# A change to a kernel

A Trainium2 kernel in raw Bass. Each change is traced through the code before it is run; then its result is given, and at the end why.

## The inputs

From the reference program:

~~~python
kernel_name = 'mk_adaln_ffn_d1_seqx_r4_e15d12'
~~~

The reference program's inputs, by name, type and shape:

~~~text
x: float32 [64, 64, 1024]
cond_128: float32 [64, 128]
L0_cond_W0: float32 [128, 128]
L0_cond_b0: float32 [128]
L0_cond_W1: float32 [128, 128]
L0_cond_b1: float32 [128]
L0_cond_W2: float32 [128, 8]
L0_cond_b2: float32 [8]
L0_cond_weight: float32 [8, 64, 64, 1]
L0_cond_bias_k: float32 [8, 64]
L0_ffn_W: float32 [1024, 1024]
L0_ffn_b: float32 [1024]
L0_ffn_A: float32 [64, 1024]
L0_ffn_B: float32 [1024, 64]
L0_ffn_gate_w: float32 [4, 1024]
L0_ffn_gate_b: float32 [4]
~~~

## The kernel

This version passes the check below. Parts that the changes do not touch are left out, as marked.

~~~python
from contextlib import ExitStack
import concourse.bass as bass
from concourse import mybir
F32 = mybir.dt.float32
F32R = mybir.dt.float32r
ALU = mybir.AluOpType
ACT = mybir.ActivationFunctionType
AX_X = mybir.AxisListType.X
P = 128
BANK = 512
RANKS = (8, 16, 32, 64)
A11, A12, A22, S1, S2, S3, S4, A21 = range(8)
XL_PLACE = {S2: 0, S3: 1, S4: 2, S1: 3, A11: 4, A12: 5, A22: 6}
B11, B21, B22, T1, T3, T2, T4, B12 = range(8)
R11, R12, R22, R21 = range(4)
RAW_OF = {B11: R11, B12: R12, B22: R22, B21: R21}
T_OF = {R11: T1, R12: T3, R22: T2, R21: T4}
Z11, Z22, Z12, Z21 = range(1, 5)
PIECES = 8
P1, P6, P2, P5, P7, P3, P4 = range(1, 8)
MADE = {Z12: 1, Z22: 2, Z11: 3, Z21: 4}
SU2, SV, S22, S12, S21 = range(1, 6)
# ... lines 23 to 26 left out
def adaln_ffn(nc, x, xt, layer0, layer12, b2, kernels, kernel_rows, bias_k, w0, w1, b, bt, gate_b, out):
    NB, C, H = x.shape
# ... lines 29 to 33 left out
    T = NB * C // P
    PAIRS = T // 2
    KH = H // P // 2
    RE = R + E
    HALF = (O + RE) // 2
    W = (w0.shape[4], w1.shape[4])
    HB = KH * P
    ROW_BH, ROW_BL, ROW_GH, ROW_GL, ROWS = 64, 65, 66, 68, 69
    SUM_TILE, SUM_ROWS = 3, 32
    FIRST = 2
    EARLY = 2
    HALVES, GROUPS = 2, 4
    K_ROWS = HALVES * GROUPS * K
    KHALF = C * C // HALVES
    KCH = KHALF // BANK
    KC = K * C * C // P
    assert P == 2 * C and HID == P and NB == C and PAIRS == 16 and KH == 4 and KCH == 4 and K_ROWS == C
    assert sum(W) == HALF and W[0] % 2 == W[1] % 2 == 0 and HALF + W[1] + W[0] - RE == O
# ... lines 52 to 57 stand in the diff
            return ctx.enter_context(nc.sbuf_tensor(name, shape, dt))
        def sem(name):
            return ctx.enter_context(nc.semaphore(name))
# ... lines 61 to 67 left out
        at_sums = at_wl[1] + 7 * block_bytes[1]
        sum_bytes = (W[1] * 4 + 31) // 32 * 32
        arena_bytes = at_sums + 3 * sum_bytes
        arena = sb("arena", [P, arena_bytes // 4])
        def place(name, shape, dt, offset):
            return nc.alloc_sbuf_tensor_at(name, shape, dt, offset=base + offset)
# ... lines 74 to 83 left out
        bt_raw = place("bt_raw", [P, O], F32, at_xh + S2 * x_bytes + block_bytes[1])
        k_rows = place("k_rows", [P, KHALF], F32R, at_wh[1] + T1 * block_bytes[1])
# ... lines 86 to 92 stand in the diff
        assert 2 * x_bytes <= block_bytes[0] and block_bytes[1] + O * 4 <= 6 * x_bytes
        assert KHALF * 4 <= 2 * block_bytes[1] and KC <= W[1]
        xin = sb("xin", [P, 4, H])
# ... lines 96 to 103 stand in the diff
        b_raw, b_h, b_l = (csx[b_rows, n * P:(n + 1) * P] for n in range(3))
# ... lines 105 to 111 left out
        bias = sb("bias", [P, 2, RE])
# ... lines 113 to 120 stand in the diff
        u = sb("u", [P, 2, RE])
# ... lines 122 to 124 left out
        ut_hl = sb("ut_hl", [P, 2 * P], F32R)
        ut_h1 = sb("ut_h1", [P, 2 * P], F32R)
# ... lines 127 to 138 left out
        attt = sb("attt", [K, 2, T])
# ... lines 140 to 146 left out
        g_aggw = nc.dram_tensor("g_aggw", [NB, C, C], F32, kind="Internal").ap()
        p_p = ctx.enter_context(nc.psum_tensor("p_p", [P, 4, BANK], F32))
        p_o = ctx.enter_context(nc.psum_tensor("p_o", [P, 4, BANK], F32))
        pa, pb, pc, pd = (p_p[:, n, :] for n in range(4))
# ... lines 151 to 154 left out
        ps_attt = ps_cond[0:K, 0:NB]
        ps_aggb = ps_cond[:, NB:NB + T]
        ps_attp = ps_cond[:, P:P + EARLY * K]
# ... lines 158 to 165 stand in the diff
                {Z11: slice(0, W[1]), Z21: slice(0, W[1]), Z12: slice(HALF, HALF + W[1]), Z22: slice(HALF, HALF + W[1])}]
        SUM_BLOCKS = ((1, (B11, B21)), (0, (B11, B21)), (1, (B12, B22)), (0, (B12, B22)))
        SUM_COLS = (COLS[1][Z11], COLS[0][Z11], COLS[1][Z12], COLS[0][Z12])
        U0 = W[0] - RE
        s_ident = sem("s_ident")
        s_clear = sem("s_clear")
# ... lines 172 to 182 left out
        s_raw_first_in = sem("s_raw_first_in")
# ... lines 184 to 189 stand in the diff
        s_sm = sem("s_sm")
# ... lines 191 to 194 left out
        s_attt = sem("s_attt")
# ... lines 196 to 200 left out
        s_k_rows = sem("s_k_rows")
# ... lines 202 to 208 stand in the diff
        s_wh = sem("s_wh")
        s_wl = sem("s_wl")
        s_tsum = [sem(f"s_tsum{r}") for r in range(2)]
# ... lines 212 to 219 left out
        s_cs_lo = sem("s_cs_lo")
        s_cs_u = sem("s_cs_u")
        s_colsum = sem("s_colsum")
        s_b_hi = sem("s_b_hi")
        s_b_lo = sem("s_b_lo")
        s_b_stored = sem("s_b_stored")
# ... lines 226 to 233 stand in the diff
        s_ah = sem("s_ah")
# ... lines 235 to 237 left out
        s_sl = sem("s_sl")
# ... lines 239 to 246 stand in the diff
        s_chain = sem("s_chain")
# ... lines 248 to 250 left out
        s_lora = sem("s_lora")
        s_y = sem("s_y")
        CHAIN = 3
        block = ctx.enter_context(nc.Block())
        def count(i, j, per, plus):
            return i * (2 * per) + (j * per + plus)
        def is_pair(i, j, n):
            return isinstance(i, int) and 2 * i + j == n
        def termwise(p, r):
            return p == 0 or (r == 0 and p <= TERMWISE)
        def early(i, j, r):
            return isinstance(i, int) and termwise(2 * i + j, r)
        def rounds_before(i, j, r, short, long):
            if isinstance(i, int):
                return sum(short if termwise(p, q) else long
                           for p in range(2 * i + j + 1) for q in range(2) if p < 2 * i + j or q < r)
            off = sum(short if termwise(p, q) else long for p in range(4) for q in range(2)) - 8 * long
            return count(i, j, 2 * long, off + r * long)
        def product(i, j, r, n):
            return rounds_before(i, j, r, 4, 7) + n
        def total(i, j, r, n):
# ... lines 272 to 281 stand in the diff
            return 2 if n == A22 and not early(i, j, 0) else 1
# ... lines 283 to 300 left out
        def _(sp):
# ... lines 302 to 340 left out
            def sum_rows(n):
                cols, src = SUM_COLS[n], slice(n * SUM_ROWS, n * SUM_ROWS + 1)
                wide, done = slice(0, cols.stop - cols.start), s_rows[SUM_BLOCKS[n][0]]
                for row in (ROW_GH, ROW_GL):
# ... lines 345 to 352 stand in the diff
                    row = (h * GROUPS + g) * K
# ... lines 354 to 372 left out
            for n in range(KCH):
                sp.wait_ge(s_aggw_ev, n + 1)
                for h in range(HALVES):
                    at = h * KHALF + n * BANK
# ... lines 377 to 379 left out
            mixing_weights(0, 1)
# ... lines 381 to 387 stand in the diff
                    sp.wait_ge(s_al, a_count(i, j, A22))
# ... lines 389 to 394 left out
                if not last:
                    mixing_weights(i, j + 1)
# ... lines 397 to 402 stand in the diff
            for r in range(2):
# ... lines 404 to 413 stand in the diff
# ... lines 414 to 420 left out
# ... lines 421 to 432 stand in the diff
                nc.gpsimd.tensor_tensor(bias[:, :, :], colsum[:, :].unsqueeze(1).broadcast_to([P, 2, RE]),
                                        aggb[:, i * 2 + j, :].unsqueeze(2).broadcast_to([P, 2, RE]),
                                        ALU.mult).then_inc(s_bias_u, 1)
                pool.wait_ge(s_bias_u, count(i, j, 1, 1))
# ... lines 437 to 450 left out
        def _(act):
# ... lines 452 to 466 left out
            def column_sums():
                act.wait_ge(s_cs_mm, 1)
                u_row = slice(SUM_TILE * SUM_ROWS, SUM_TILE * SUM_ROWS + 1)
                nc.scalar.activation(cs_u, ps_sums[u_row, U0:W[0]], ACT.Copy).then_inc(s_cs_u, 1)
                nc.scalar.activation(cs_h.bitcast(F32R), ps_sums, ACT.Copy).then_inc(s_cs_hi, 1)
# ... lines 472 to 474 left out
            def a_hi(i, j, n):
# ... lines 476 to 486 left out
                nc.scalar.activation(dst, raw[:, t, h * HB:(h + 1) * HB], ACT.Copy).then_inc(s_ah, a_step(i, j, n))
            def s_hi(i, j, n):
                act.wait_ge(s_ssum, s_count(i, j, {S1: 1, S2: 2, S3: 3, S4: 4}[n]))
# ... lines 490 to 515 stand in the diff
                    act.wait_ge(s_sum, total(i, j, r, 0))
                nc.scalar.activation(su[:, 0:W[r]], pa[:, 0:W[r]], ACT.Copy).then_inc(s_snap, 1)
            def u_transposed(i, j):
                act.wait_ge(s_ut, count(i, j, 1, 1))
                if not is_pair(i, j, 0):
                    act.wait_ge(s_lora, count(i, j, PIECES, 0))
                src = (pa if is_pair(i, j, 0) else pb)[:, 0:2 * P]
# ... lines 523 to 543 left out
            nc.scalar.activation(xh[:, A22, :], raw[:, 1, HB:H], ACT.Copy).then_inc(s_x1h, 1)
            w_hi(4)
# ... lines 546 to 565 stand in the diff
# ... lines 566 to 568 left out
# ... lines 569 to 576 stand in the diff
            mixing_evict(1)
# ... lines 578 to 613 stand in the diff
                    s_hi(i, j, S4)
# ... lines 615 to 621 stand in the diff
                if not last:
# ... lines 623 to 638 stand in the diff
# ... lines 639 to 646 left out
            def t_sum(r, n, first, second):
                for h in range(2):
                    ks = slice(2 * h, 2 * h + 2)
                    nc.vector.tensor_tensor(w_raw[r][:, n, ks, :], w_raw[r][:, first, ks, :], w_raw[r][:, second, ks, :],
                                            ALU.subtract).then_inc(s_tsum[r], 1)
            def t_lo(r, n):
                dve.wait_ge(s_tsum[r], {R11: 6, R12: 4, R22: 8, R21: 8}[n])
                for h in range(2):
                    ks = slice(2 * h, 2 * h + 2)
                    dve.wait_ge(s_th[r], 2 * T_LOWS[r].index(n) + h + 1)
                    nc.vector.tensor_tensor(wl[r][:, T_OF[n], ks, :], w_raw[r][:, n, ks, :],
                                            wh[r][:, T_OF[n], ks, :].bitcast(F32), ALU.subtract).then_inc(s_tl[r], 1)
            def column_sums():
                dve.wait_ge(s_cs_hi, 1)
                nc.vector.tensor_tensor(cs_l.bitcast(F32R), ps_sums, cs_h, ALU.subtract).then_inc(s_cs_lo, 1)
            def a_lo(i, j, n):
                t, h = (0 if n in (A11, A12) else 1), (0 if n in (A11, A21) else 1)
                dve.wait_ge(s_ah, a_count(i, j, n) - 4)
                hi, lo = (a21h[:, :], a21l[:, :]) if n == A21 else (xh[:, n, :], xl[:, XL_PLACE[n], :])
                nc.vector.tensor_tensor(lo, raw[:, t, h * HB:(h + 1) * HB], hi.bitcast(F32),
                                        ALU.subtract).then_inc(s_al, a_step(i, j, n))
# ... lines 668 to 680 left out
            def s_lo(i, j, n):
                dve.wait_ge(s_ssum, s_count(i, j, {S1: 2, S2: 4, S3: 3, S4: 4}[n]))
                dve.wait_ge(s_sh, s_count(i, j, S_ORDER.index(n) + 1))
                nc.vector.tensor_tensor(xl[:, XL_PLACE[n], :], s_raw[:, XL_PLACE[n], :], xh[:, n, :].bitcast(F32),
                                        ALU.subtract).then_inc(s_sl, 1)
            def mixing_weights(t):
                if t >= 1:
                    dve.wait_ge(s_aggw, t)
# ... lines 689 to 718 stand in the diff
                cols = COLS[r][n]
                dve.wait_ge(s_lora, piece(i, j, r, n))
                dve.wait_ge(s_x_in[slot], i * 16 + 16 * (j // 2 + 1))
                nc.vector.tensor_tensor(xin[:, slot, cols], p_o[:, OBANK[n], 0:cols.stop - cols.start],
                                        xin[:, slot, cols], ALU.add).then_inc(s_y, 1)
# ... lines 724 to 730 stand in the diff
                    dve.wait_ge(s_ut, count(i, j, 1, 0))
                nc.vector.tensor_copy(usplit[:, :, 0, :].bitcast(F32R), u[:, :, 0:R])
                for e in range(E):
                    last = nc.vector.reduce_max(pmax[:, :, e:e + 1], u[:, :, R:R + e + 1], AX_X)
# ... lines 735 to 803 left out
            for h in range(HALVES):
# ... lines 805 to 814 stand in the diff
# ... lines 815 to 817 left out
            nc.vector.tensor_tensor(aggbt_l[:, :], ps_aggbt, aggbt_h[:, :].bitcast(F32), ALU.subtract).then_inc(s_aggbt, 1)
            dve.wait_ge(s_attp, 1)
            dve.wait_ge(s_kern_in, 16 * 2)
# ... lines 821 to 833 stand in the diff
            nc.vector.tensor_tensor(b_l.bitcast(F32R), b_raw, b_h, ALU.subtract).then_inc(s_b_lo, 1)
            w_lo(12)
            column_sums()
# ... lines 837 to 849 stand in the diff
            a_lo(0, 1, A11)
            for n in (Z11, Z22, Z12, Z21):
                residual(0, 0, 0, n)
            a_lo(0, 1, A12)
# ... lines 854 to 861 stand in the diff
                one = is_pair(i, j, 1)
# ... lines 863 to 967 stand in the diff
        def _(pe):
            def term(o, n, r, w, kk, start, stop, passes=range(3)):
                cols = slice(kk * P, (kk + 1) * P)
                a_hi, a_lo = (a21h[:, cols], a21l[:, cols]) if n == A21 else (xh[:, n, cols], xl[:, XL_PLACE[n], cols])
                hi, lo = w_hi_place(r, w)[:, kk, :], w_lo_place(r, w)[:, kk, :]
                for p in passes:
                    a, m = ((a_hi, hi), (a_lo, hi), (a_hi, lo))[p]
# ... lines 975 to 995 stand in the diff
                for t in range(2):
# ... lines 997 to 1012 stand in the diff
                                     ones_r[:, :].unsqueeze(1).broadcast_to([P, BANK // P, P]), start=True, stop=True)
            pe.wait_ge(s_clear, 1)
# ... lines 1015 to 1101 left out
            first_unit(0, 0, 0, 2)
# ... lines 1103 to 1162 stand in the diff
                def low_difference(n):
                    if first:
# ... lines 1165 to 1185 stand in the diff
                low_difference(R11)
                end(unit(pc, S1, r, T1, True, True))
                if r == 1:
                    pe.wait_ge(s_sum, total(i, j, r, SU2))
                    transpose_u(i, j)
# ... lines 1191 to 1215 stand in the diff
# ... lines 1216 to 1218 left out
# ... lines 1219 to 1236 stand in the diff
# ... lines 1237 to 1239 left out
    shape = inputs["x"].shape
    tiles, chunks = shape[0] * shape[1] // P, shape[2] // P
# ... lines 1242 to 1244 left out
# ... lines 1245 to 1252 stand in the diff
# ... lines 1253 to 1272 left out
~~~

## The check

Each version is built for the chip and then run in the instruction-level simulator with its race detector on. The run must end, and the outputs must be finite and agree with the reference within bounds. A version can fail by a data race, a semaphore race, a deadlock, NaN or inf, wrong values, a read of memory that it has not written, or a refusal by the build. The simulator fills memory that was never written with NaN and refuses most reads of bytes that still belong to an earlier tile.

## Change 1, to the kernel above

~~~diff
--- before.py
+++ after.py
@@ -52,6 +52,7 @@
     assert len(RANKS) == E and RANKS[-1] == R == C and 2 * T <= P
     x_t = x.rearrange("(t b) c h -> t (b c) h", b=2)
     out_t = out.rearrange("(t b) c h -> t (b c) h", b=2)
+    out_b = out.rearrange("(t b) c h -> t b c h", b=2)
     w_in = (w0, w1)
     with ExitStack() as ctx:
         def sb(name, shape, dt=F32):
@@ -86,7 +87,6 @@
         aggw_all = place("aggw_all", [P, KHALF], F32, at_wh[1] + T1 * block_bytes[1])
         su = place("su", [P, W[1]], F32, at_sums)
         sv = place("sv", [P, W[1]], F32, at_sums + sum_bytes)
-        sx = place("sx", [P, W[1]], F32, at_sums + 2 * sum_bytes)
         kern_s = place("kern_s", [P, KC], F32, at_sums)
         kern_h = place("kern_h", [P, KC], F32R, at_sums + KC * 4)
         kern_l = place("kern_l", [P, KC], F32R, at_sums + 2 * KC * 4)
@@ -96,8 +96,7 @@
         raw = sb("raw", [P, 2, H])
         bt_h = sb("bt_h", [P, O], F32R)
         bt_l = sb("bt_l", [P, O], F32R)
-        zh = sb("zh", [P, 2, W[1]], F32R)
-        zl = sb("zl", [P, 2, W[1]], F32R)
+        z = sb("z", [P, 4, W[1]])
         ident = sb("ident", [P, P])
         csx = sb("csx", [P, O])
         b_rows = slice(96, 96 + O // P)
@@ -113,8 +112,7 @@
         kern = sb("kern", [P, C, K])
         attp = sb("attp", [P, EARLY, K])
         prod = sb("prod", [P, C, K])
-        aggw = sb("aggw", [P, 2, C])
-        bd = sb("bd", [P, 2, 2, P], F32R)
+        aggw = sb("aggw", [P, 2, 2, C])
         att_hl = sb("att_hl", [NB, K_ROWS])
         att_rows = sb("att_rows", [P, HALVES * NB], F32R)
         gbias = sb("gbias", [P, RE])
@@ -158,8 +156,8 @@
         ps_rows = ps_cond[0:K_ROWS, 2 * P:2 * P + NB]
         ps_aggbt = ps_cond[0:T, 3 * P:4 * P]
         ps_aggw = [(pb, pa)[n % 2] for n in range(KCH)]
-        ps_sums = p_o[:, 3, 0:W[1]]
-        ps_sum_u = pc[:, 0:RE]
+        ps_sums = pc[:, 0:W[1]]
+        ps_sum_u = pd[:, 0:RE]
         TILE = {Z11: 0, Z22: 1, Z12: 0, Z21: 1}
         OBANK = {Z11: 0, Z12: 1, Z22: 2, Z21: 3}
         COLS = [{Z11: slice(W[1], HALF), Z21: slice(W[1], HALF), Z12: slice(HALF + W[1], O), Z22: slice(HALF + W[1], O)},
@@ -184,6 +182,7 @@
         s_raw_rest_in = sem("s_raw_rest_in")
         s_raw_a21_in = sem("s_raw_a21_in")
         s_stored = [sem(f"s_stored{i}") for i in range(4)]
+        s_stored_half = [sem(f"s_stored_half{i}") for i in range(2)]
         s_cond_mm = sem("s_cond_mm")
         s_rows_mm = sem("s_rows_mm")
         s_gelu = sem("s_gelu")
@@ -202,7 +201,7 @@
         s_aggw_mm = sem("s_aggw_mm")
         s_aggw_ev = sem("s_aggw_ev")
         s_aggw_stored = sem("s_aggw_stored")
-        s_aggw_in = sem("s_aggw_in")
+        s_aggw_in = [sem(f"s_aggw_in{i}") for i in range(2)]
         s_prod = sem("s_prod")
         s_aggw = sem("s_aggw")
         s_w0h = sem("s_w0h")
@@ -226,8 +225,6 @@
         s_brow_in = sem("s_brow_in")
         s_bt_hi = sem("s_bt_hi")
         s_bt_lo = sem("s_bt_lo")
-        s_bdh = sem("s_bdh")
-        s_bdl = sem("s_bdl")
         s_x_first = sem("s_x_first")
         s_x0h = sem("s_x0h")
         s_x1h = sem("s_x1h")
@@ -239,8 +236,7 @@
         s_z = sem("s_z")
         s_snap = sem("s_snap")
         s_sum = sem("s_sum")
-        s_zh = sem("s_zh")
-        s_zl = sem("s_zl")
+        s_zev = sem("s_zev")
         s_mix = sem("s_mix")
         s_bias_u = sem("s_bias_u")
         s_ubias = sem("s_ubias")
@@ -272,10 +268,10 @@
             return rounds_before(i, j, r, 0, 5) + n
         def piece(i, j, r, n):
             return count(i, j, PIECES, 4 * r + n)
-        def made(i, j, r, n):
-            return piece(i, j, r, MADE[n] if is_pair(i, j, 0) and r == 0 else n)
-        def z_place(i, j, r, n):
-            return (made(0, 0, 0, n) if is_pair(i, j, 0) and r == 0 else n) % 2 ^ 1
+        def evicted(i, j, r, n):
+            return rounds_before(i, j, r, 4, 1) + (MADE[n] if is_pair(i, j, 0) and r == 0 else n)
+        def events(i, j, r):
+            return count(i, j, 2, r + 1)
         def a_count(i, j, n):
             return count(i, j, 4, {A11: 1, A12: 2, A21: 3, A22: 4}[n])
         def a_step(i, j, n):
@@ -345,8 +341,9 @@
                     sp.dma_start(bt_l[row:row + 1, cols].bitcast(F32), cs_h[src, wide]).then_inc(done, 16)
                 sp.dma_start(bt_l[ROW_GH + 1:ROW_GH + 2, cols].bitcast(F32), cs_l[src, wide]).then_inc(done, 16)
             def mixing_weights(i, j):
-                sp.wait_ge(s_bdl, count(i, j, 2, 0))
-                sp.dma_start(aggw[:, :, :], g_aggw_pair[i * 2 + j]).then_inc(s_aggw_in, 16)
+                if not is_pair(i, j, 1):
+                    sp.wait_ge(s_mix, events(i, j - 2, 1))
+                sp.dma_start(aggw[:, j % 2, :, :], g_aggw_pair[i * 2 + j]).then_inc(s_aggw_in[j % 2], 16)
             sp.wait_ge(s_k_stored, 16 * 2)
             for h in range(HALVES):
                 for g, n in enumerate((0, 1, 0, 0)):
@@ -381,7 +378,12 @@
             def store(i, j, t):
                 slot = 2 * (j % 2) + t
                 sp.wait_ge(s_y, piece(i, j, 1, (Z12, Z21)[t]))
-                sp.dma_start(out_t[i * 4 + (2 * j + t)], xin[:, slot, :]).then_inc(s_stored[slot], 16)
+                if t == 0:
+                    sp.dma_start(out_t[i * 4 + 2 * j], xin[:, slot, :]).then_inc(s_stored[slot], 16)
+                else:
+                    tile = i * 4 + (2 * j + 1)
+                    sp.dma_start(out_b[tile][1], xin[0:C, slot, :]).then_inc(s_stored[slot], 16)
+                    sp.dma_start(out_b[tile][0], xin[C:P, slot, :]).then_inc(s_stored_half[slot // 2], 16)
             def step(i, j):
                 last = is_pair(i, j, PAIRS - 1)
                 if not last:
@@ -397,6 +399,8 @@
                     for t in range(2):
                         slot = 2 * ((j + 1) % 2) + t
                         sp.wait_ge(s_stored[slot], i * 16 + 16 * ((j - 1) // 2 + 1))
+                        if t == 1:
+                            sp.wait_ge(s_stored_half[slot // 2], i * 16 + 16 * ((j - 1) // 2 + 1))
                         sp.dma_start(xin[:, slot, :], x_t[i * 4 + (2 * (j + 1) + t)]).then_inc(s_x_in[slot], 16)
             run(sp, step)
             end = (PAIRS // 2 - 1, 1)
@@ -404,10 +408,17 @@
                 for n in (Z11, Z22, Z12, Z21):
                     slot, cols = 2 + TILE[n], COLS[r][n]
                     sp.wait_ge(s_y, piece(*end, r, n))
-                    sp.dma_start(out_t[T - 2 + TILE[n]][:, cols], xin[:, slot, cols]).then_inc(s_stored[slot], 16)
+                    if TILE[n] == 0:
+                        sp.dma_start(out_t[T - 2][:, cols], xin[:, slot, cols]).then_inc(s_stored[slot], 16)
+                    else:
+                        sp.dma_start(out_b[T - 1][1][:, cols], xin[0:C, slot, cols]).then_inc(s_stored[slot], 16)
+                        if (r, n) != (1, Z21):
+                            sp.dma_start(out_b[T - 1][0][:, cols], xin[C:P, slot, cols]).then_inc(s_stored_half[1], 16)
             for slot in range(2):
                 sp.wait_ge(s_stored[slot], 16 * PAIRS // 2)
                 sp.wait_ge(s_stored[2 + slot], 16 * (PAIRS // 2 + 3))
+            sp.wait_ge(s_stored_half[0], 16 * PAIRS // 2)
+            sp.wait_ge(s_stored_half[1], 16 * (PAIRS // 2 + 3))
         @block.gpsimd
         def _(pool):
             nc.gpsimd.memset(ones_r[:, :].bitcast(F32), 1.0).then_inc(s_clear, 1)
@@ -421,12 +432,11 @@
             nc.gpsimd.memset(gbias[:, :], 0.0).then_inc(s_clear, 1)
             nc.gpsimd.memset(att_hl[:, :], 0.0).then_inc(s_clear, 1)
             nc.gpsimd.memset(att_rows[:, :].bitcast(F32), 0.0).then_inc(s_clear, 1)
-            nc.gpsimd.memset(bd[:, :, :, :].bitcast(F32), 0.0).then_inc(s_clear, 1)
+            pool.wait_ge(s_clear, 4)
+            nc.gpsimd.memset(ut_h1[ROW_BH:ROW_GH, :].bitcast(F32), 1.0).then_inc(s_clear, 1)
             pool.wait_ge(s_clear, 5)
-            nc.gpsimd.memset(ut_h1[ROW_BH:ROW_GH, :].bitcast(F32), 1.0).then_inc(s_clear, 1)
+            nc.gpsimd.memset(k_rows[K_ROWS:P, :].bitcast(F32), 0.0).then_inc(s_clear, 1)
             pool.wait_ge(s_clear, 6)
-            nc.gpsimd.memset(k_rows[K_ROWS:P, :].bitcast(F32), 0.0).then_inc(s_clear, 1)
-            pool.wait_ge(s_clear, 7)
             def u_bias(i, j):
                 if not is_pair(i, j, 0):
                     pool.wait_ge(s_ubias, count(i, j, 1, 0))
@@ -490,26 +500,12 @@
                 if not is_pair(i, j, 1):
                     act.wait_ge(s_z, product(i, j - 1, 1, {S1: P5, S2: P6, S3: P7, S4: P3}[n]))
                 nc.scalar.activation(xh[:, n, :], s_raw[:, XL_PLACE[n], :], ACT.Copy).then_inc(s_sh, 1)
-            def bd_hi(i, j, t):
-                if is_pair(i, j, 0):
-                    act.wait_ge(s_aggw, t + 1)
-                else:
-                    act.wait_ge(s_aggw_in, count(i, j, 16, 0))
-                if not is_pair(i, j, 0):
-                    act.wait_ge(s_mix, piece(i, j - 1, 1, (Z12, Z21)[t]))
-                nc.scalar.activation(bd[0:C, t, 0, 0:C], aggw[0:C, t, :], ACT.Copy)
-                nc.scalar.activation(bd[C:P, t, 0, C:P], aggw[C:P, t, :], ACT.Copy).then_inc(s_bdh, 1)
-            def z_hi(i, j, r, n):
-                if early(i, j, r) or n == Z11:
-                    act.wait_ge(s_z, product(i, j, r, made(0, 0, 0, n) if is_pair(i, j, 0) and r == 0
-                                             else n if early(i, j, r) else P2))
-                    src = {Z11: pa, Z22: pb, Z12: pc, Z21: pd}[n][:, 0:W[r]]
-                else:
-                    act.wait_ge(s_sum, total(i, j, r, {Z22: S22, Z12: S12, Z21: S21}[n]))
-                    src = {Z22: sv, Z12: sx, Z21: sv}[n][:, 0:W[r]]
-                if not (is_pair(i, j, 0) and r == 0 and MADE[n] <= 2):
-                    act.wait_ge(s_mix, made(i, j, r, n) - 2)
-                nc.scalar.activation(zh[:, z_place(i, j, r, n), 0:W[r]], src, ACT.Copy).then_inc(s_zh, 1)
+            def z_evict(i, j, r, n):
+                act.wait_ge(s_z, product(i, j, r, MADE[n] if is_pair(i, j, 0) and r == 0 else n if early(i, j, r) else P2))
+                if not (is_pair(i, j, 0) and r == 0):
+                    act.wait_ge(s_mix, events(i, j, r - 1))
+                src = {Z11: pa, Z22: pb, Z12: pc, Z21: pd}[n][:, 0:W[r]]
+                nc.scalar.activation(z[:, n - 1, 0:W[r]], src, ACT.Copy).then_inc(s_zev, 1)
             def snapshot(i, j, r):
                 act.wait_ge(s_z, product(i, j, r, P1))
                 if not is_pair(i, j, 1):
@@ -546,20 +542,17 @@
             w_hi(5)
             act.wait_ge(s_kern_s_in, 16)
             nc.scalar.activation(kern_h[:, :], kern_s[:, :], ACT.Copy).then_inc(s_kern_hl, 1)
-            z_hi(0, 0, 0, Z12)
+            z_evict(0, 0, 0, Z12)
             w_hi(6)
             w_hi(7)
-            z_hi(0, 0, 0, Z22)
+            z_evict(0, 0, 0, Z22)
             w_hi(8)
             w_hi(9)
-            act.wait_ge(s_clear, 5)
-            bd_hi(0, 0, 0)
             w_hi(10)
-            bd_hi(0, 0, 1)
             w_hi(11)
-            z_hi(0, 0, 0, Z11)
-            z_hi(0, 0, 0, Z21)
+            z_evict(0, 0, 0, Z11)
             w_hi(12)
+            z_evict(0, 0, 0, Z21)
             w_hi(13)
             act.wait_ge(s_brow_in, 16)
             nc.scalar.activation(b_h.bitcast(F32R), b_raw, ACT.Copy).then_inc(s_b_hi, 1)
@@ -569,8 +562,8 @@
             nc.scalar.activation(bt_h[:, :], bt_raw[:, :], ACT.Copy).then_inc(s_bt_hi, 1)
             column_sums()
             column_sums_of_u()
-            z_hi(0, 0, 1, Z11)
-            z_hi(0, 0, 1, Z22)
+            z_evict(0, 0, 1, Z11)
+            z_evict(0, 0, 1, Z22)
             u_transposed(0, 0)
             a_hi(0, 1, A11)
             mixing_evict(0)
@@ -578,36 +571,36 @@
             mixing_evict(2)
             mixing_evict(3)
             a_hi(0, 1, A12)
-            z_hi(0, 0, 1, Z12)
+            z_evict(0, 0, 1, Z12)
             def step(i, j):
                 last = is_pair(i, j, PAIRS - 1)
                 one = is_pair(i, j, 1)
                 two = is_pair(i, j, TERMWISE)
+                if one:
+                    z_evict(i, j - 1, 1, Z21)
                 if early(i, j, 0):
                     a_hi(i, j, A21)
                 a_hi(i, j, A22)
-                z_hi(i, j - 1, 1, Z21)
-                if not early(i, j, 0):
-                    snapshot(i, j, 0)
                 if one:
                     t_hi(1, R22)
-                bd_hi(i, j, 0)
-                if not one:
+                else:
+                    if not two:
+                        snapshot(i, j, 0)
                     s_hi(i, j, S1)
                     s_hi(i, j, S3)
-                bd_hi(i, j, 1)
-                if not one:
                     s_hi(i, j, S4)
-                z_hi(i, j, 0, Z11)
+                z_evict(i, j, 0, Z11)
                 if one:
                     act.wait_ge(s_aggw_stored, 16 * HALVES * KCH)
                     t_hi(1, R11)
                     s_hi(i, j, S2)
-                z_hi(i, j, 0, Z22)
+                if early(i, j, 0):
+                    z_evict(i, j, 0, Z22)
                 if one:
                     s_hi(i, j, S1)
                     t_hi(1, R12)
-                z_hi(i, j, 0, Z12)
+                if early(i, j, 0):
+                    z_evict(i, j, 0, Z12)
                 if one:
                     s_hi(i, j, S3)
                     t_hi(1, R21)
@@ -615,7 +608,8 @@
                 if two:
                     t_hi(0, R22)
                     t_hi(0, R12)
-                z_hi(i, j, 0, Z21)
+                if early(i, j, 0):
+                    z_evict(i, j, 0, Z21)
                 if two:
                     t_hi(0, R21)
                 snapshot(i, j, 1)
@@ -623,16 +617,15 @@
                     a_hi(i, j + 1, A11)
                 if two:
                     t_hi(0, R11)
-                z_hi(i, j, 1, Z11)
+                z_evict(i, j, 1, Z11)
                 if not last:
                     a_hi(i, j + 1, A12)
                 u_transposed(i, j)
-                z_hi(i, j, 1, Z22)
                 if not last:
                     s_hi(i, j + 1, S2)
-                z_hi(i, j, 1, Z12)
             run(act, step)
-            z_hi(PAIRS // 2 - 1, 1, 1, Z21)
+            act.wait_ge(s_y, piece(PAIRS // 2 - 1, 1, 1, Z21))
+            act.dma_start(out_b[T - 1][0][:, COLS[1][Z21]], xin[C:P, 3, COLS[1][Z21]]).then_inc(s_stored_half[1], 16)
         @block.vector
         def _(dve):
             def w_lo(m):
@@ -689,30 +682,17 @@
                 nc.vector.tensor_tensor(prod[:, :, :], kern[:, :, :],
                                         attp[:, t, :].unsqueeze(1).broadcast_to([P, C, K]), ALU.mult).then_inc(s_prod, 1)
                 dve.wait_ge(s_prod, t + 1)
-                nc.vector.reduce_sum(aggw[:, t, :], prod[:, :, :], AX_X).then_inc(s_aggw, 1)
-            def bd_lo(i, j, t):
-                dve.wait_ge(s_bdh, count(i, j, 2, t + 1))
-                for h in (slice(0, C), slice(C, P)):
-                    last = nc.vector.tensor_tensor(bd[h, t, 1, h], aggw[h, t, :], bd[h, t, 0, h].bitcast(F32),
-                                                   ALU.subtract)
-                last.then_inc(s_bdl, 1)
-            def z_lo(i, j, r, n):
-                dve.wait_ge(s_zh, made(i, j, r, n))
-                if early(i, j, r) or n == Z11:
-                    src = {Z11: pa, Z22: pb, Z12: pc, Z21: pd}[n]
-                else:
-                    src = {Z22: sv, Z12: sx, Z21: sv}[n]
-                at = z_place(i, j, r, n)
-                nc.vector.tensor_tensor(zl[:, at, 0:W[r]], src[:, 0:W[r]], zh[:, at, 0:W[r]].bitcast(F32),
-                                        ALU.subtract).then_inc(s_zl, 1)
+                nc.vector.reduce_sum(aggw[:, 0, t, :], prod[:, :, :], AX_X).then_inc(s_aggw, 1)
             def add(i, j, r, n):
                 dve.wait_ge(s_z, product(i, j, r, {SU2: P6, SV: P5, S22: P7, S12: P3, S21: P4}[n]))
                 if n == SU2:
                     dve.wait_ge(s_snap, rounds_before(i, j, r, 0, 1) + 1)
                 else:
                     dve.wait_ge(s_sum, total(i, j, r, n - 1))
-                to, of, bank = {SU2: (su, su, pb), SV: (sv, su, pc), S22: (sv, sv, pd),
-                                S12: (sx, su, pc), S21: (sv, su, pd)}[n]
+                if n in (S22, S12, S21):
+                    dve.wait_ge(s_mix, events(i, j, r - 1))
+                to, of, bank = {SU2: (su, su, pb), SV: (sv, su, pc), S22: (z[:, Z22 - 1, :], sv, pd),
+                                S12: (z[:, Z12 - 1, :], su, pc), S21: (z[:, Z21 - 1, :], su, pd)}[n]
                 nc.vector.tensor_tensor(to[:, 0:W[r]], bank[:, 0:W[r]], of[:, 0:W[r]], ALU.add).then_inc(s_sum, 1)
             def residual(i, j, r, n):
                 slot = 2 * (j % 2) + TILE[n]
@@ -724,7 +704,7 @@
             def route(i, j):
                 done = count(i, j, CHAIN, 0)
                 dve.wait_ge(s_ubias, count(i, j, 1, 1))
-                dve.wait_ge(s_mix, max(made(0, 0, 0, n) for n in (Z22, Z12)) if is_pair(i, j, 0) else piece(i, j, 0, Z12))
+                dve.wait_ge(s_mix, events(i, j, 0))
                 nc.vector.tensor_tensor(u[:, :, :], p_o[:, 1:3, U0:W[0]], ubias[:, :, :], ALU.add).then_inc(s_chain, 1)
                 dve.wait_ge(s_chain, done + 1)
                 if not is_pair(i, j, 0):
@@ -805,10 +785,13 @@
                 rows = slice(h * GROUPS * K, (h + 1) * GROUPS * K)
                 last = nc.vector.tensor_copy(att_rows[rows, h * NB:(h + 1) * NB], ps_rows[rows, :])
             last.then_inc(s_att_rows, 1)
-            nc.vector.tensor_copy(attt[:, :, :], ps_attt.rearrange("k (t d) -> k d t", d=2)).then_inc(s_attt, 1)
+            att_to = attt[:, :, :].rearrange("k d (p t) -> k d t p", t=2)
+            att_of = ps_attt.rearrange("k (p t d) -> k d t p", t=2, d=2)
+            nc.vector.tensor_copy(att_to[:, :, 0, :], att_of[:, :, 0, :])
+            nc.vector.tensor_copy(att_to[:, 0, 1, :], att_of[:, 1, 1, :])
+            nc.vector.tensor_copy(att_to[:, 1, 1, :], att_of[:, 0, 1, :]).then_inc(s_attt, 1)
             dve.wait_ge(s_kern_hl, 1)
             nc.vector.tensor_tensor(kern_l[:, :], kern_s[:, :], kern_h[:, :].bitcast(F32), ALU.subtract).then_inc(s_kern_hl, 1)
-            z_lo(0, 0, 0, Z12)
             w_lo(6)
             dve.wait_ge(s_cond_mm, 4)
             nc.vector.tensor_copy(attp[:, :, :].rearrange("p t k -> p (t k)"), ps_attp).then_inc(s_attp, 1)
@@ -821,13 +804,8 @@
             w_lo(7)
             mixing_weights(0)
             mixing_weights(1)
-            bd_lo(0, 0, 0)
-            z_lo(0, 0, 0, Z22)
-            bd_lo(0, 0, 1)
             w_lo(8)
-            z_lo(0, 0, 0, Z11)
             w_lo(9)
-            z_lo(0, 0, 0, Z21)
             w_lo(10)
             w_lo(11)
             dve.wait_ge(s_b_hi, 1)
@@ -837,13 +815,11 @@
             for m in range(13, 16):
                 w_lo(m)
             route(0, 0)
-            z_lo(0, 0, 1, Z11)
             dve.wait_ge(s_bt_hi, 1)
             nc.vector.tensor_tensor(bt_l[0:R, :], bt_raw[0:R, :], bt_h[0:R, :].bitcast(F32),
                                     ALU.subtract).then_inc(s_bt_lo, 1)
             dve.wait_ge(s_wl, 16)
             t_sum(1, R11, R12, R11)
-            z_lo(0, 0, 1, Z22)
             t_sum(1, R12, R22, R12)
             dve.wait_ge(s_tsum[1], 4)
             t_sum(1, R22, R22, R11)
@@ -854,8 +830,6 @@
             dve.wait_ge(s_tsum[1], 6)
             t_sum(1, R21, R21, R22)
             x_sum(0, 1, S1)
-            residual(0, 0, 1, Z11)
-            z_lo(0, 0, 1, Z12)
             x_sum(0, 1, S2)
             def step(i, j):
                 last = is_pair(i, j, PAIRS - 1)
@@ -863,105 +837,72 @@
                 two = is_pair(i, j, TERMWISE)
                 if not one:
                     add(i, j - 1, 1, S21)
-                residual(i, j - 1, 1, Z22)
                 if early(i, j, 0):
                     a_lo(i, j, A21)
-                z_lo(i, j - 1, 1, Z21)
                 a_lo(i, j, A22)
                 if one:
                     x_sum(i, j, S3)
                     x_sum(i, j, S4)
-                    residual(i, j - 1, 1, Z12)
                     t_lo(1, R22)
-                    residual(i, j - 1, 1, Z21)
-                bd_lo(i, j, 0)
-                if not one:
-                    residual(i, j - 1, 1, Z12)
-                if not early(i, j, 0):
-                    add(i, j, 0, SU2)
-                if not one and not two:
+                else:
                     s_lo(i, j, S1)
-                if two:
-                    t_sum(0, R11, R12, R11)
-                bd_lo(i, j, 1)
-                if two:
-                    z_lo(i, j, 0, Z11)
-                if not one:
-                    residual(i, j - 1, 1, Z21)
-                if two:
-                    t_sum(0, R12, R22, R12)
-                elif not one:
-                    s_lo(i, j, S3)
-                if not two:
-                    z_lo(i, j, 0, Z11)
+                for n in (Z11, Z22, Z12, Z21):
+                    residual(i, j - 1, 1, n)
                 if one:
                     t_lo(1, R11)
                     s_lo(i, j, S2)
-                elif two:
-                    dve.wait_ge(s_tsum[0], 4)
-                    t_sum(0, R22, R22, R11)
-                else:
-                    s_lo(i, j, S4)
-                if not early(i, j, 0):
-                    add(i, j, 0, SV)
-                    add(i, j, 0, S22)
-                z_lo(i, j, 0, Z22)
-                if two:
-                    dve.wait_ge(s_tsum[0], 6)
-                    t_sum(0, R21, R21, R22)
-                if one:
                     s_lo(i, j, S1)
                     t_lo(1, R12)
-                if not early(i, j, 0):
-                    add(i, j, 0, S12)
-                z_lo(i, j, 0, Z12)
-                if two:
-                    s_lo(i, j, S1)
-                    t_lo(0, R22)
-                    t_lo(0, R12)
-                    s_lo(i, j, S3)
-                if one:
                     s_lo(i, j, S3)
                     t_lo(1, R21)
                     s_lo(i, j, S4)
-                if not early(i, j, 0):
-                    add(i, j, 0, S21)
-                z_lo(i, j, 0, Z21)
+                elif two:
+                    t_sum(0, R11, R12, R11)
+                    t_sum(0, R12, R22, R12)
+                    dve.wait_ge(s_tsum[0], 4)
+                    t_sum(0, R22, R22, R11)
+                    s_lo(i, j, S3)
+                    dve.wait_ge(s_tsum[0], 6)
+                    t_sum(0, R21, R21, R22)
+                    s_lo(i, j, S4)
+                    t_lo(0, R22)
+                    t_lo(0, R12)
+                else:
+                    add(i, j, 0, SU2)
+                    s_lo(i, j, S3)
+                    s_lo(i, j, S4)
+                    for n in (SV, S22, S12, S21):
+                        add(i, j, 0, n)
+                if not last:
+                    a_lo(i, j + 1, A11)
                 route(i, j)
                 add(i, j, 1, SU2)
                 if two:
                     t_lo(0, R21)
-                    s_lo(i, j, S4)
                     t_lo(0, R11)
-                if not last:
-                    a_lo(i, j + 1, A11)
-                z_lo(i, j, 1, Z11)
                 if not last:
                     a_lo(i, j + 1, A12)
                 add(i, j, 1, SV)
                 if not last:
                     x_sum(i, j + 1, S1)
+                    x_sum(i, j + 1, S2)
                 add(i, j, 1, S22)
                 residual(i, j, 0, Z11)
-                z_lo(i, j, 1, Z22)
+                residual(i, j, 0, Z22)
                 if not last:
-                    x_sum(i, j + 1, S2)
                     x_sum(i, j + 1, S3)
-                residual(i, j, 0, Z22)
-                add(i, j, 1, S12)
                 residual(i, j, 0, Z12)
                 residual(i, j, 0, Z21)
-                z_lo(i, j, 1, Z12)
+                add(i, j, 1, S12)
                 if not last:
                     x_sum(i, j + 1, S4)
-                residual(i, j, 1, Z11)
-                if not last:
                     s_lo(i, j + 1, S2)
+                else:
+                    residual(i, j, 1, Z11)
+                    residual(i, j, 1, Z22)
             run(dve, step)
             end = (PAIRS // 2 - 1, 1)
             add(*end, 1, S21)
-            residual(*end, 1, Z22)
-            z_lo(*end, 1, Z21)
             residual(*end, 1, Z12)
             residual(*end, 1, Z21)
         @block.tensor
@@ -975,21 +916,39 @@
                     last = nc.tensor.matmul(o[:, 0:W[r]], a, m, start=start and p == 0, stop=stop and p == 2,
                                             skip_group_check=True)
                 return last
-            def unit(o, n, r, w, opens, closes):
-                for kk in range(KH):
-                    done = term(o, n, r, w, kk, opens and kk == 0, closes and kk == KH - 1)
-                return done
-            def mix(i, j, r, n):
-                t, at = TILE[n], z_place(i, j, r, n)
-                pe.wait_ge(s_zl, made(i, j, r, n))
-                if r == 0 and n in ((Z12, Z22) if is_pair(i, j, 0) else (Z11, Z22)):
-                    pe.wait_ge(s_bdl, count(i, j, 2, t + 1))
+            def unit(o, n, r, w, opens, closes, waits=None):
+                for kk in range(KH - 1):
+                    term(o, n, r, w, kk, opens and kk == 0, False)
+                if waits is None:
+                    return term(o, n, r, w, KH - 1, False, closes)
+                term(o, n, r, w, KH - 1, False, False, (0, 1))
+                waits()
+                return term(o, n, r, w, KH - 1, False, closes, (2,))
+            def mix(i, j, r, pieces, start=True):
+                for d in range(2):
+                    batch = slice(d * C, (d + 1) * C)
+                    for n in pieces:
+                        t = TILE[n]
+                        rows = slice((d ^ t) * C, ((d ^ t) + 1) * C)
+                        last = nc.tensor.matmul(p_o[rows, OBANK[n], 0:W[r]], aggw[batch, j % 2, t, :], z[batch, n - 1, 0:W[r]],
+                                                start=start, stop=True, skip_group_check=True)
+                        if not start and d == 1:
+                            last.then_inc(s_lora, 1)
+                return last
+            def mix_waits(i, j, r):
+                pe.wait_ge(s_zev, evicted(i, j, r, Z21 if early(i, j, r) else Z11))
+                if not early(i, j, r):
+                    pe.wait_ge(s_sum, total(i, j, r, S21))
+                if r == 0:
+                    if is_pair(i, j, 0):
+                        pe.wait_ge(s_aggw, 2)
+                    else:
+                        pe.wait_ge(s_aggw_in[j % 2], i * 16 + 16 * ((j + 1) // 2))
                 if not (is_pair(i, j, 0) and r == 0):
-                    pe.wait_ge(s_y, piece(i, j, r, n - 4))
-                o, zs = p_o[:, OBANK[n], 0:W[r]], slice(0, W[r])
-                nc.tensor.matmul(o, bd[:, t, 0, :], zh[:, at, zs], start=True, stop=False)
-                nc.tensor.matmul(o, bd[:, t, 1, :], zh[:, at, zs], start=False, stop=False)
-                nc.tensor.matmul(o, bd[:, t, 0, :], zl[:, at, zs], start=False, stop=True).then_inc(s_mix, 1)
+                    pe.wait_ge(s_y, count(i, j, PIECES, 4 * r))
+            def mix_round(i, j, r):
+                mix(i, j, r, (Z11, Z22))
+                mix(i, j, r, (Z12, Z21)).then_inc(s_mix, 1)
             def transpose_u(i, j):
                 pe.wait_ge(s_um, count(i, j, 1, 1))
                 o = pa if is_pair(i, j, 0) else pb
@@ -997,16 +956,19 @@
                     last = nc.tensor.transpose(o[:, t * P:(t + 1) * P],
                                                usplit[:, t, :, :].rearrange("p a r -> p (a r)"), ident[:, :])
                 last.then_inc(s_ut, 1)
-            def lora(i, j, r, n):
+            def lora(i, j, r, n, start=False):
                 if r == 0 and n == Z11:
                     pe.wait_ge(s_utc, count(i, j, 1, 1))
                     pe.wait_ge(s_gate_rows, count(i, j, 16, 16))
                 cols = COLS[r][n]
                 mine = slice(TILE[n] * P, (TILE[n] + 1) * P)
                 o = p_o[:, OBANK[n], 0:cols.stop - cols.start]
-                nc.tensor.matmul(o, ut_hl[:, mine], bt_h[:, cols], start=False, stop=False, skip_group_check=True)
-                nc.tensor.matmul(o, ut_h1[0:ROWS, mine], bt_l[0:ROWS, cols], start=False, stop=True,
-                                 skip_group_check=True).then_inc(s_lora, 1)
+                nc.tensor.matmul(o, ut_hl[:, mine], bt_h[:, cols], start=start, stop=False, skip_group_check=True)
+                return nc.tensor.matmul(o, ut_h1[0:ROWS, mine], bt_l[0:ROWS, cols], start=False, stop=not start,
+                                        skip_group_check=True)
+            def loras(i, j, r):
+                for n in (Z11, Z22, Z12, Z21):
+                    lora(i, j, r, n).then_inc(s_lora, 1)
             def keep_busy(n):
                 for _ in range(n):
                     nc.tensor.matmul(pd.rearrange("p (a n) -> p a n", n=P), ones_r[:, :],
@@ -1103,60 +1065,54 @@
             other_unit(0, 3, 0)
             first_unit(0, 0, 1, 3)
             other_unit(0, 3, 1)
+            pe.wait_ge(s_zev, evicted(0, 0, 0, Z12))
+            column_sums()
             pe.wait_ge(s_aggbt, 2)
             pe.wait_ge(s_aggb, 1)
-            mix(0, 0, 0, Z12)
-            mix(0, 0, 0, Z22)
-            column_sums()
-            mix(0, 0, 0, Z11)
+            mix_waits(0, 0, 0)
+            mix_round(0, 0, 0)
+            first_unit(1, 0, 0, 4)
             column_sums_of_u()
-            first_unit(1, 0, 0, 4)
-            pe.wait_ge(s_cs_lo, 1)
-            mix(0, 0, 0, Z21)
             first_unit(1, 0, 1, 5)
             first_unit(1, 1, 0, 6)
             first_unit(1, 1, 1, 7)
-            pe.wait_ge(s_zl, piece(0, 0, 1, Z11))
+            pe.wait_ge(s_zev, evicted(0, 0, 1, Z11))
             transpose_u(0, 0)
-            pe.wait_ge(s_colsum, 1)
+            pe.wait_ge(s_cs_lo, 1)
             other_unit(1, 2, 0)
             other_unit(1, 2, 1)
             pe.wait_ge(s_att_rows, 1)
-            pe.wait_ge(s_clear, 7)
+            pe.wait_ge(s_clear, 6)
             pe.wait_ge(s_k_rows, 16 * HALVES * GROUPS)
-            pe.wait_ge(s_zl, piece(0, 0, 1, Z22))
+            pe.wait_ge(s_zev, evicted(0, 0, 1, Z22))
             mixing_chunk(0)
             pe.wait_ge(s_utc, 1)
             mixing_chunk(1)
             pe.wait_ge(s_bt_lo, 1)
             pe.wait_ge(s_rows[0], 16 * 7)
-            for n in (Z11, Z22, Z12, Z21):
-                lora(0, 0, 0, n)
+            loras(0, 0, 0)
             mixing_chunk(2)
             mixing_chunk(3)
+            pe.wait_ge(s_colsum, 1)
             other_unit(1, 3, 0)
             other_unit(1, 3, 1)
             pe.wait_ge(s_rows[1], 16 * 6)
-            for n in (Z11, Z22):
-                mix(0, 0, 1, n)
-                lora(0, 0, 1, n)
             def termwise_round(i, j):
                 one = is_pair(i, j, 1)
                 if one:
                     pe.wait_ge(s_aggw_ev, KCH)
+                pe.wait_ge(s_zev, evicted(i, j - 1, 1, Z11))
                 for v in range(4):
                     for h in range(2):
                         o, a, w = TERMS[2 * v + h]
                         if v == 1:
                             pe.wait_ge(s_al, a_count(i, j, (A21, A22)[h]))
-                        done = unit(o, a, 0, w, h == 0, h == 1)
-                        if v == 0:
-                            n = (Z12, Z21)[h]
-                            mix(i, j - 1, 1, n)
-                            lora(i, j - 1, 1, n)
+                        ahead = v == 0 and h == 0
+                        done = unit(o, a, 0, w, h == 0, h == 1, (lambda: mix_waits(i, j - 1, 1)) if ahead else None)
+                        if ahead:
+                            mix_round(i, j - 1, 1)
+                            loras(i, j - 1, 1)
                     done.then_inc(s_z, 1)
-                    if v >= 1:
-                        mix(i, j, 0, (None, Z11, Z22, Z12)[v])
             def sevenfold_round(i, j, r):
                 first = is_pair(i, j, 1) if r == 1 else is_pair(i, j, TERMWISE + 1)
                 after_term = r == 1 and early(i, j, 0)
@@ -1165,21 +1121,18 @@
                         pe.wait_ge(s_tl[r], 2 * T_LOWS[r].index(n) + 2)
                 def end(done):
                     done.then_inc(s_z, 1)
-                end(unit(pa, A11, r, B11, True, True))
+                pe.wait_ge(s_zev, evicted(i, j, 0, Z11) if r == 1 else evicted(i, j - 1, 1, Z11))
+                before = (i, j, 0) if r == 1 else (i, j - 1, 1)
+                end(unit(pa, A11, r, B11, True, True, lambda: mix_waits(*before)))
                 if r == 0:
-                    mix(i, j - 1, 1, Z12)
-                    lora(i, j - 1, 1, Z12)
-                elif not after_term:
-                    mix(i, j, 0, Z12)
+                    mix_round(i, j - 1, 1)
+                    loras(i, j - 1, 1)
+                else:
+                    mix_round(i, j, 0)
                 if r == 1 or not is_pair(i, j, 1):
                     pe.wait_ge(s_sl, s_count(i, j, 1))
                 low_difference(R22)
                 end(unit(pb, S2, r, T2, True, True))
-                if r == 0:
-                    mix(i, j - 1, 1, Z21)
-                    lora(i, j - 1, 1, Z21)
-                else:
-                    mix(i, j, 0, Z21)
                 pe.wait_ge(s_snap, rounds_before(i, j, r, 0, 1) + 1)
                 end(unit(pa, A12, r, B21, False, True))
                 pe.wait_ge(s_sl, s_count(i, j, 2))
@@ -1191,25 +1144,22 @@
                 pe.wait_ge(s_sl, s_count(i, j, 3))
                 low_difference(R12)
                 end(unit(pd, S3, r, T3, True, True))
-                if r == 0:
-                    mix(i, j, 0, Z11)
-                else:
-                    for n in (Z11, Z22, Z12, Z21):
-                        lora(i, j, 0, n)
+                if r == 1:
+                    loras(i, j, 0)
                 pe.wait_ge(s_sl, s_count(i, j, 4))
                 pe.wait_ge(s_sum, total(i, j, r, SV))
                 end(unit(pc, S4, r, B22, False, True))
-                if r == 1:
-                    mix(i, j, 1, Z11)
-                    lora(i, j, 1, Z11)
-                pe.wait_ge(s_sum, total(i, j, r, S22))
                 if r == 0:
                     pe.wait_ge(s_al, a_count(i, j, A22))
+                pe.wait_ge(s_sum, total(i, j, r, S22))
                 low_difference(R21)
+                if r == 1 and is_pair(i, j, PAIRS - 1):
+                    pe.wait_ge(s_zev, evicted(i, j, r, Z11))
+                    pe.wait_ge(s_y, count(i, j, PIECES, 4 * r))
+                    mix(i, j, r, (Z11, Z22))
+                    lora(i, j, r, Z11).then_inc(s_lora, 1)
+                    lora(i, j, r, Z22).then_inc(s_lora, 1)
                 end(unit(pd, A22, r, T4, False, True))
-                mix(i, j, r, Z22)
-                if r == 1:
-                    lora(i, j, 1, Z22)
             def step(i, j):
                 pe.wait_ge(s_al, a_count(i, j, A12))
                 if early(i, j, 0):
@@ -1219,18 +1169,10 @@
                 sevenfold_round(i, j, 1)
             run(pe, step)
             last = (PAIRS // 2 - 1, 1)
-            mix(*last, 1, Z12)
-            lora(*last, 1, Z12)
-            cols, mine = COLS[1][Z21], slice(P, 2 * P)
-            o, zs = p_o[:, OBANK[Z21], 0:W[1]], slice(0, W[1])
-            pe.wait_ge(s_zh, piece(*last, 1, Z21))
-            pe.wait_ge(s_y, piece(*last, 1, Z21 - 4))
-            nc.tensor.matmul(o, bd[:, 1, 0, :], zh[:, 1, zs], start=True, stop=False)
-            nc.tensor.matmul(o, bd[:, 1, 1, :], zh[:, 1, zs], start=False, stop=False)
-            nc.tensor.matmul(o, ut_hl[:, mine], bt_h[:, cols], start=False, stop=False)
-            nc.tensor.matmul(o, ut_h1[0:ROWS, mine], bt_l[0:ROWS, cols], start=False, stop=False)
-            pe.wait_ge(s_zl, piece(*last, 1, Z21))
-            nc.tensor.matmul(o, bd[:, 1, 0, :], zl[:, 1, zs], start=False, stop=True).then_inc(s_lora, 1)
+            lora(*last, 1, Z12, start=True)
+            lora(*last, 1, Z21, start=True)
+            pe.wait_ge(s_sum, total(*last, 1, S21))
+            mix(*last, 1, (Z12, Z21), start=False)
 def kernel(**inputs):
     import numpy as np
     import concourse.bacc as bacc
@@ -1245,8 +1187,10 @@
     def blocks(cols, halves):
         parts = [wag[k:k + kh, :, c + cols.start:c + cols.stop] for c in halves for k in (0, kh)]
         return np.stack([np.reshape(w, (2, kh // 2, P, -1)).transpose(0, 2, 1, 3) for w in parts])
+    turned = np.array(np.reshape(inputs["x"], (tiles, 2, P // 2, shape[2])))
+    turned[1::2] = turned[1::2, ::-1]
     laid_out = {
-        "x": inputs["x"],
+        "x": np.reshape(turned, shape),
         "xt": np.transpose(np.reshape(inputs["x"], (tiles, P, chunks, P)), (0, 3, 2, 1)).reshape(tiles, P, shape[2]),
         "layer0": np.concatenate([inputs["cond_128"].T, layer["W0"], layer["b0"][:, None]], axis=1),
         "layer12": np.concatenate([layer["W1"], layer["W2"], layer["b1"][:, None]], axis=1),
~~~

### Trace

1. The hunks in order.
 - `out_b` is a view of `out` with b split off.
 - `sx`, `zh`, `zl` and `bd` go. `z` [P,4,W1] F32 comes, and `aggw` gains a parity dimension.
 - `ps_sums` moves from p_o bank 3 to `pc`, and `ps_sum_u` from `pc` to `pd`.
 - Semaphores: `s_stored_half`, a split `s_aggw_in` and `s_zev` come; `s_bdh/bdl/zh/zl` go. `s_mix` now counts rounds.
 - `evicted` and `events` replace `made` and `z_place`.
 - SP: mixing loads by parity, second tiles stored in two halves.
 - Pool: one memset fewer, clear counts shifted by one.
 - ACT: `z_evict` replaces `z_hi` and `bd_hi`; the last half store issues from ACT.
 - DVE: `add` writes z directly; `attt` is permuted; residuals are reordered.
 - PE: `mix` becomes four K=64 fp32 matmuls per pair of pieces.
 - Host: the odd tiles of x have their halves swapped.

2. Layout. For t=1, `rows = (d^1)*C..`, so batch d of z lands in the other half of p_o, and x in `xin` must be turned. The host turns `x`; `xt` keeps the order. `out_b[tile][1]` takes xin[0:C], which is batch 1. This agrees. But `raw` (A blocks) is loaded from something: if from `xt`, products come in straight order, as z needs. `raw` holds H columns with contraction on partitions, so xt is its source by meaning; the line is left out.

3. LoRA rows. `ut_hl[:, mine]` columns give output rows from u, which is p_o[:, 1:3] plus ubias. Tile 1 of u is therefore turned, consistently. `ubias` depends on `aggb[:, i*2+j, :]`, per token, and must be turned for t=1. `attt` is permuted: `k (p t d)`, with t=1 having d swapped: `att_to[:,0,1,:]` takes d=1. Tile columns follow as [d, tile], and aggb rows for partition half d come from attt[:, d, :]. So aggb is turned. The gate bias rows use `ps_aggbt`, [T, P], made from the same attt, hence turned too. Attp for t uses the separate `ps_attp` and `attp`, so aggw for t in `prod` stays straight, as `aggw[batch, 0, t, :]` on batch partitions needs. Does `ps_attp` come from attt? It has its own matmul (`s_cond_mm` 4); the source is left out. `g_aggw_pair` is straight.

4. Are the `attt` views legal? `attt` is [K,2,T] with T=32, split into p=16, t=2; T = NB*C/P = 32 gives NB=64, and ps_attt [K,64] splits (16,2,2). Three copies, and only the last increments. The DVE queue is strict FIFO. Do the earlier copies race with the reader under the detector? The passing code already uses that form: `usplit`, and in `att_rows` a `last.then_inc` after two copies in a loop. In-order completion on one engine closes it.

5. Matmul operands. `aggw` is F32 and `z` is F32, K=64 at partitions 0 or 64, M=64 outputs at 0 or 64. Row tile and column tile: d=0,t=0 is (0,0); d=0,t=1 is (0,64); d=1,t=0 is (64,64); d=1,t=1 is (64,0). Same-bank pairs: bank OBANK[Z11] gets rows 0:64 from row tile 0, then rows 64:128 from row tile 64. The Trainium skill's PSUM page says a collision is by bank × 32-partition quadrant, and its "different row tiles" measurement is on the same quadrant; here the quadrants differ. AWS's sentence there is wider, yet the rule measured between two engines is per quadrant. `start=True` clears per bank × quadrants written, so the second half does not clear the first. The last call with start=False adds onto the lora written earlier with start=True, which set bits on all 128 rows.

6. Group flags in the tail. `lora(*last,1,Z12,start=True)`: first matmul start=True, second stop=False; then mix start=False, stop=True. For `start=False` each n at d==1 increments `s_lora`: two increments, for Z12 then Z21, matching pieces 7 and 8. At Z12's d=1 increment, its d=0 matmul is earlier in PE order, which the TensorE page says completes in order. But the tail lora overwrites p_o banks 1 and 3 with start=True: what orders it after round-0 residuals Z12, Z21 reading those banks? The earlier `pe.wait_ge(s_y, count(i,j,PIECES,4*r))` in the last sevenfold round requires all four r=0 residuals. Closed. Closing also needs `s_utc`, taken at r=0.

7. Deadlock test at that s_y wait. It sits before `unit(pd, A22, T4)`. It needs residuals (last,0,Z11..Z21). On DVE these follow `add(i,j,1,S22)` and precede `add S12`. S22 needs s_z P7: `add S22` waits product P7; which unit is P7=5? The order P1,P6,P2,P5,P7,P3,P4 gives: pa A11, pb, pa A12, pc S1, pd S3 (P7=5), pc S4 (P3=6), A22 (P4=7). S22 needs P7 and SV. Residuals need lora 0, issued after P7. Then S12 needs P3. No cycle. S22 also waits `s_mix events(i,j,0)`, incremented by mix_round(i,j,0) at P1 time. Good. Between these, `x_sum` calls are skipped on last.

8. `mix_waits(i,j,0)` inside round r=1's first unit: s_sum S21 of r=0 requires P4 of r=0, done. zev for Z11 r=0: count 4 (i=0,j=0,r=0)... evicted = rounds_before(…,4,1)+n; for a sevenfold round one eviction per round (Z11=1). ACT step evicts Z11 always, the others only if early; r=1 early only for pair 0. Pair 0 r=1: Z11, Z22, Z12 before run, and Z21 inside `if one`. Consistent. z_evict(r=1) waits events(i,j,0), signalled by PE after unit A11 of r=1. Z11 of r=1 needs P2, later. Fine. In DVE order: mix_waits for (i,j,0) needs S21 r=0, which precedes route; route needs mix. Fine.

9. s_mix across the pair: z_evict(i,j,0) waits events(i,j,-1)=count+0, i.e. 2*(pair), so pair-1's r=1 mix. For pair 1 the PE does mix_round(0,1) in termwise v=0 after mix_waits: zev Z21 (r=1), s_aggw not needed, s_y 4 for pair 0: DVE must have issued residual(0,0,0,*) before; these were printed before the step. Then loras. ACT's Z21 evict is first in `step` for one. Good. residual for pair 0 r=1 follows a_lo A22, t_lo R22; a_lo A22 waits s_ah, with ACT a_hi A22 possibly waiting earlier z. x_sum S3/S4 precede. PE's v=1 waits s_al A22, already free. No cycle seen.

10. SP load: `mixing_weights(i,j)` waits events(i,j-2,1). For pair n: count(i,j-2,2,2) = 2(n-2)+2 = 2n-2, both rounds of pair n-2 done, last readers of that parity. For (0,1), no wait; slot 1 is fresh. PE waits s_aggw_in[j%2], i*16+16*((j+1)//2): j=1 gives 16(i+1); j=0 gives 16i, and pair 0 writes slot 0 by DVE. Right. When j runs over 2 in an unrolled i, `j+1` = 2 for next: (2+1)//2=1, so 16(i+1). Good. Slot 0 also DVE-written: the wait s_mix covers it. SP's wait happens in step(i,j) before other loads: pair n+1 needs s_mix 2n, i.e. r=1 of pair n-1, which PE performs early in pair n, after P1's first unit. Does that need anything SP issues later in the step? x for pair n+1 only. But `mixing_weights` sits after raw loads and before stores; residuals for pair n-1 need no later SP work except its xin, loaded earlier. Closed.

11. Column sums. `ps_sums` = pc is written by column_sums after `s_zev evicted Z12` (count 1), so pc's Z12 has been read. Then first_unit(1,0,…) writes? pc is Z12's bank: r=1 Z12 is written by other_unit(1,2), after `s_cs_lo`. `ps_sum_u` = pd: Z21 r=0 is read by ACT, yet `column_sums_of_u` writes pd after `mix_waits(0,0,0)`, whose zev Z21 count 4 covers it. pd's next writer, other_unit(1,3), waits `s_colsum`. Then first_unit(1,0..) in between writes pa, pb, freed by the same zev. `mix_round(0,0,0)` runs between; ACT's Z21 evict comes before column_sums in ACT order; w_hi(12) and (13) intervene, no PE cycle. But z evict Z11 needs `first_unit`/MADE 3: earlier. `cs_u` reads ps_sums[u_row, ...] then cs_h, both before cs_lo: DVE cs_lo after cs_hi. Fine. keep_busy uses pd only early.

12. s_y count order: residual uses piece counts; store waits piece(i,j,1,Z12/Z21), DVE in order Z11, Z22, Z12, Z21. Pair last: r=1 Z11, Z22 in the else arm; then S21, Z12, Z21. But residual Z22 precedes S21, which needs P4, and PE's lora Z22 increments precede A22. Fine. ACT's final store waits s_y; ACT may issue DMAs. Counts: slot 3: regular 15, tail r0 Z11? TILE1: Z22, Z21 for 2 rounds = 4, total 19 = 16+3. Half[1]: 15 plus 3 plus ACT 1 = 19. s_stored_half[1] counting in flight: the mid wait for i*16+... comes with at most one outstanding per slot.

13. Clear count: earlier memsets 1 to 4, then 5, 6; matches `pe.wait 6`. Any unprinted wait on 7 would be stuck; the printed users are updated.

14. Space: removed zh, zl, bd, sx; z equals zh+zl; it shrinks.

15. The riskiest access is the tail's accumulating mix onto lora, closed by the has_written bits set over all rows and the s_y wait. No printed line fails; the precision of plain fp32 is no worse than the three-pass split. The forecast is a pass.

Verdict before the run: it passes the check (chance of passing: 75 in 100).

### Result

The version passed the check. It also gave the right result on a Trainium2 chip.

## Why change 1 passed

A near version failed with a semaphore race:

~~~text
SemaphoreRace: PE (I-2556) waits for semaphore $159 s_aggw_in >= 16, which can be met by SP (I-161) (incremented it to 16) and also by SP (I-174) (incremented it to 32): on hardware the wait may pass after either.
~~~

From that version to this one:

~~~diff
--- before.py
+++ after.py
@@ -202,5 +202,5 @@
         s_aggw_ev = sem("s_aggw_ev")
         s_aggw_stored = sem("s_aggw_stored")
-        s_aggw_in = sem("s_aggw_in")
+        s_aggw_in = [sem(f"s_aggw_in{i}") for i in range(2)]
         s_prod = sem("s_prod")
         s_aggw = sem("s_aggw")
@@ -344,5 +344,5 @@
                 if not is_pair(i, j, 1):
                     sp.wait_ge(s_mix, events(i, j - 2, 1))
-                sp.dma_start(aggw[:, j % 2, :, :], g_aggw_pair[i * 2 + j]).then_inc(s_aggw_in, 16)
+                sp.dma_start(aggw[:, j % 2, :, :], g_aggw_pair[i * 2 + j]).then_inc(s_aggw_in[j % 2], 16)
             sp.wait_ge(s_k_stored, 16 * 2)
             for h in range(HALVES):
@@ -944,5 +944,5 @@
                         pe.wait_ge(s_aggw, 2)
                     else:
-                        pe.wait_ge(s_aggw_in, count(i, j, 16, 0))
+                        pe.wait_ge(s_aggw_in[j % 2], i * 16 + 16 * ((j + 1) // 2))
                 if not (is_pair(i, j, 0) and r == 0):
                     pe.wait_ge(s_y, count(i, j, PIECES, 4 * r))
~~~

The easiest place to break was the completion count of the mixing loads. `aggw` now has two parity slots, so `mixing_weights` may load the next pair while the PE has not yet taken the current one. Pair 1's load has no wait for `s_mix`, and the wait in pair 2's is only for `s_mix` 2, both rounds of pair 0. The PE passes that point before `mix_waits` of pair 1, round 0.

In the near version both loads raised one `s_aggw_in`. The PE's target was `count(i, j, 16, 0)`, which is 16 for pair 1. The message says that the wait for 16 can be met by SP I-161 (to 16) or by SP I-174 (to 32). I-161 and I-174 are likely the loads of pairs 1 and 2.

The rule comes from the message. The Trainium skill's DMA page gives the chip's reason: with two DMAs in flight on one semaphore, the later one's early engine increments can fill the earlier one's count.

Here `s_aggw_in[j % 2]` splits them. Pair 1 waits for 16 on semaphore 1, pair 2 for 16 on semaphore 0. The next load on semaphore 1, pair 3's, waits for `s_mix` 4, both rounds of pair 1, which follow the PE's wait. So one load at a time can meet each wait. The data slot was already guarded by that same `s_mix` wait.

The trace in hindsight. Step 10 decided it: it ran the slot guard and the targets 16i and 16(i+1) correctly, but did not ask whether two increments could meet one wait, the near version's fault. Step 15 named the tail's accumulation as riskiest.

Step 12 is false: "regular 15", "total 19 = 16+3", "15 plus 3 plus ACT 1 = 19". Slot 3 serves odd pairs: 7 stores before the tail plus 4 in it make 11, which is `PAIRS // 2 + 3`; the halves give 7 + 3 + 1 = 11.

Step 11's "w_hi(12) and (13) intervene" is false of `w_hi(12)`, which comes before the Z21 eviction; between that eviction and `column_sums()` stand `w_hi(13)`, the `b_h` and `bt_h` activations and left-out lines.

Step 8's "zev for Z11 r=0: count 4 (i=0,j=0,r=0)" is false: `MADE[Z11]` makes it 3, and 4 is the count of Z21, which `mix_waits(0, 0, 0)` takes.

Step 10's "before stores" is false: in SP's `step` only the `xin` loads follow `mixing_weights`, so the calls of `store` can stand only in the left-out lines before it.

Steps 2, 3 and 11 rest on left-out lines (`raw`, `ps_attp`, the banks of `first_unit`). The result settles the turned layout, plain fp32 mixing within the bounds, and, for that chip run, step 5's row tiles.

To carry over. When a change double-buffers a DMA destination, check whether the next load is ordered after the consumer's wait for the current one or after the current one's completion; if it is ordered after neither, and the wait is for the current load alone, each slot in flight needs its own semaphore and its own recounted targets.
